# Self-attention block: the slots in which the cross-attention context is split into high and low parts during the main loop

A Trainium2 kernel in raw Bass, reviewed for correctness before it was run.

## The reference

~~~python
import numpy as np
import jax
import jax.numpy as jnp
def _softmax(x, axis=-1):
    return jax.nn.softmax(x, axis=axis)
def _gelu(x):
    return jax.nn.gelu(x, approximate=True)
def _silu(x):
    return jax.nn.silu(x)
def _sigmoid(x):
    return jax.nn.sigmoid(x)
def _layernorm(x, axis=-1, eps=1e-05):
    m = jnp.mean(x, axis=axis, keepdims=True)
    v = jnp.var(x, axis=axis, keepdims=True)
    return (x - m) / jnp.sqrt(v + eps)
def _scatter_add(tgt, idx, src, axis=0):
    return tgt.at[idx].add(src)
def _segment_sum(src, seg, n):
    return jax.ops.segment_sum(src, seg, n)
kernel_name = 'mk_decoder_postln_d1_seqx_r4_5496be'
def setup_inputs(seed: int=0):
    np.random.seed(seed)
    _w = jnp.asarray
    def _rec_inputs():
        import jax
        import jax.numpy as jnp
        _rk = jax.random.key(seed)
        x = -0.0003929 + 0.9999 * jax.random.normal(jax.random.fold_in(_rk, 1), (8, 112, 512), jnp.float32)
        _lenS = 112 - jax.random.randint(jax.random.fold_in(_rk, 7), (8,), 0, max(1, 112 // 4) + 1, jnp.int32)
        _lenS2 = 375 - jax.random.randint(jax.random.fold_in(_rk, 8), (8,), 0, max(1, 375 // 4) + 1, jnp.int32)
        _ctx_1024P = jax.random.normal(jax.random.fold_in(_rk, 11), (8, 16, 256), jnp.float32)
        _ctx_1024c = jax.random.dirichlet(jax.random.fold_in(_rk, 511), 0.3 * jnp.ones((16,), jnp.float32), (8, 375))
        _ctx_1024t = jnp.einsum('bsk,bkd->bsd', _ctx_1024c, _ctx_1024P)
        _ctx_1024t = _ctx_1024t * jax.lax.rsqrt(jnp.mean(jnp.square(_ctx_1024t)) + 1e-12) * 0.953939
        ctx_1024 = 0.000227908 + 0.99994 * (_ctx_1024t + 0.3 * jax.random.normal(jax.random.fold_in(_rk, 611), (8, 375, 256), jnp.float32))
        return (x, ctx_1024)
    x, ctx_1024 = _rec_inputs()
    def _L0_attn_setup():
        import jax, jax.numpy as jnp
        import numpy as np
        DIM = 512
        N_HEADS = 16
        HEAD_DIM = DIM // N_HEADS
        WINDOW = 64
        B, S = (2, 512)
        key = jax.random.key(seed)
        kx, kq, kk, kv, ko = jax.random.split(key, 5)
        bound = 1.0 / np.sqrt(DIM)
        x = jax.random.normal(kx, (B, S, DIM), dtype=jnp.float32)
        wq = jax.random.uniform(kq, (DIM, DIM), jnp.float32, -bound, bound)
        wk = jax.random.uniform(kk, (DIM, DIM), jnp.float32, -bound, bound)
        wv = jax.random.uniform(kv, (DIM, DIM), jnp.float32, -bound, bound)
        wo = jax.random.uniform(ko, (DIM, DIM), jnp.float32, -bound, bound)
        return {'x': x, 'wq': wq, 'wk': wk, 'wv': wv, 'wo': wo}
    _L0_attn_all = _L0_attn_setup()
    _L0_attn_in = {k: v for k, v in _L0_attn_all.items() if k in ('wq', 'wk', 'wv', 'wo')}
    del _L0_attn_all
    def _L0_xattn_setup():
        import jax, jax.numpy as jnp
        import numpy as np
        EPS = 1e-05
        def rmsnorm(x, g, eps=EPS):
            var = jnp.mean(jnp.square(x), axis=-1, keepdims=True)
            return x * jax.lax.rsqrt(var + eps) * g
        key = jax.random.key(seed)
        ks = jax.random.split(key, 8)
        B, Sq, Skv = (2, 1024, 128)
        dim, cdim, H, D = (512, 256, 16, 128)
        inner = H * D
        s = lambda f: 1.0 / np.sqrt(f)
        return {'hidden_states': jax.random.normal(ks[0], (B, Sq, dim), jnp.float32), 'encoder_hidden_states': jax.random.normal(ks[1], (B, Skv, cdim), jnp.float32), 'Wq': jax.random.normal(ks[2], (dim, inner), jnp.float32) * s(dim), 'Wk': jax.random.normal(ks[3], (cdim, inner), jnp.float32) * s(cdim), 'Wv': jax.random.normal(ks[4], (cdim, inner), jnp.float32) * s(cdim), 'Wo': jax.random.normal(ks[5], (inner, dim), jnp.float32) * s(inner), 'gq': jnp.ones((D,), jnp.float32), 'gk': jnp.ones((D,), jnp.float32)}
    _L0_xattn_all = _L0_xattn_setup()
    _L0_xattn_in = {k: v for k, v in _L0_xattn_all.items() if k in ('Wq', 'Wk', 'Wv', 'Wo', 'gq', 'gk')}
    del _L0_xattn_all
    def _L0_ffn_setup():
        import jax, jax.numpy as jnp
        import numpy as np
        TOPK = 2
        N_EXPERTS = 8
        ROUTE_SCALE = 1.0
        key = jax.random.key(seed)
        ks = jax.random.split(key, 7)
        B, T, C = (4, 512, 512)
        H = 352
        HS = 704
        E = N_EXPERTS
        s = 0.02
        return {'x': jax.random.normal(ks[0], (B, T, C), jnp.float32), 'gate_w': jax.random.normal(ks[1], (E, C), jnp.float32) * s, 'gate_bias': jnp.zeros((E,), jnp.float32), 'shared_gw': jax.random.normal(ks[2], (2 * HS, C), jnp.float32) * s, 'shared_dw': jax.random.normal(ks[3], (C, HS), jnp.float32) * s, 'up_w': jax.random.normal(ks[4], (E, 2 * H, C), jnp.float32) * s, 'down_w': jax.random.normal(ks[5], (E, C, H), jnp.float32) * s}
    _L0_ffn_all = _L0_ffn_setup()
    _L0_ffn_in = {k: v for k, v in _L0_ffn_all.items() if k in ('gate_w', 'gate_bias', 'shared_gw', 'shared_dw', 'up_w', 'down_w')}
    del _L0_ffn_all
    return {'x': x, 'ctx_1024': ctx_1024, 'L0_attn_wq': _L0_attn_in['wq'], 'L0_attn_wk': _L0_attn_in['wk'], 'L0_attn_wv': _L0_attn_in['wv'], 'L0_attn_wo': _L0_attn_in['wo'], 'L0_xattn_Wq': _L0_xattn_in['Wq'], 'L0_xattn_Wk': _L0_xattn_in['Wk'], 'L0_xattn_Wv': _L0_xattn_in['Wv'], 'L0_xattn_Wo': _L0_xattn_in['Wo'], 'L0_xattn_gq': _L0_xattn_in['gq'], 'L0_xattn_gk': _L0_xattn_in['gk'], 'L0_ffn_gate_w': _L0_ffn_in['gate_w'], 'L0_ffn_gate_bias': _L0_ffn_in['gate_bias'], 'L0_ffn_shared_gw': _L0_ffn_in['shared_gw'], 'L0_ffn_shared_dw': _L0_ffn_in['shared_dw'], 'L0_ffn_up_w': _L0_ffn_in['up_w'], 'L0_ffn_down_w': _L0_ffn_in['down_w']}
def reference(x, ctx_1024, L0_attn_wq, L0_attn_wk, L0_attn_wv, L0_attn_wo, L0_xattn_Wq, L0_xattn_Wk, L0_xattn_Wv, L0_xattn_Wo, L0_xattn_gq, L0_xattn_gk, L0_ffn_gate_w, L0_ffn_gate_bias, L0_ffn_shared_gw, L0_ffn_shared_dw, L0_ffn_up_w, L0_ffn_down_w):
    import jax
    import jax.numpy as jnp
    def _L0_attn_ref(x, wq, wk, wv, wo):
        import jax, jax.numpy as jnp
        import numpy as np
        DIM = 512
        N_HEADS = 16
        HEAD_DIM = DIM // N_HEADS
        WINDOW = 64
        B, S = (2, 512)
        b, s, d = x.shape
        scale = HEAD_DIM ** (-0.5)
        q = (x @ wq.T).reshape(b, s, N_HEADS, HEAD_DIM)
        k = (x @ wk.T).reshape(b, s, N_HEADS, HEAD_DIM)
        v = (x @ wv.T).reshape(b, s, N_HEADS, HEAD_DIM)
        scores = jnp.einsum('bihd,bjhd->bhij', q, k) * scale
        idx = jnp.arange(s)
        mask = idx[None, :] - idx[:, None] > WINDOW // 2
        scores = jnp.where(mask[None, None, :, :], -jnp.inf, scores)
        attn = jax.nn.softmax(scores, axis=-1)
        out = jnp.einsum('bhij,bjhd->bihd', attn, v).reshape(b, s, d)
        return out @ wo.T
    def _L0_xattn_ref(hidden_states, encoder_hidden_states, Wq, Wk, Wv, Wo, gq, gk):
        import jax, jax.numpy as jnp
        import numpy as np
        EPS = 1e-05
        def rmsnorm(x, g, eps=EPS):
            var = jnp.mean(jnp.square(x), axis=-1, keepdims=True)
            return x * jax.lax.rsqrt(var + eps) * g
        B, Sq, _ = hidden_states.shape
        Skv = encoder_hidden_states.shape[1]
        D = gq.shape[0]
        H = Wq.shape[1] // D
        scale = 1.0 / np.sqrt(D)
        q = (hidden_states @ Wq).reshape(B, Sq, H, D)
        k = (encoder_hidden_states @ Wk).reshape(B, Skv, H, D)
        v = (encoder_hidden_states @ Wv).reshape(B, Skv, H, D)
        q = rmsnorm(q, gq)
        k = rmsnorm(k, gk)
        scores = jnp.einsum('bqhd,bkhd->bhqk', q, k) * scale
        attn = jax.nn.softmax(scores, axis=-1)
        out = jnp.einsum('bhqk,bkhd->bqhd', attn, v)
        out = out.reshape(B, Sq, H * D)
        return out @ Wo
    def _L0_ffn_ref(x, gate_w, gate_bias, shared_gw, shared_dw, up_w, down_w):
        import jax, jax.numpy as jnp
        import numpy as np
        TOPK = 2
        N_EXPERTS = 8
        ROUTE_SCALE = 1.0
        B, T, C = x.shape
        xf = x.reshape(-1, C)
        yg = xf @ shared_gw.T
        y, g = jnp.split(yg, 2, axis=-1)
        shared = jax.nn.silu(g) * y @ shared_dw.T
        scores = jax.nn.sigmoid(xf @ gate_w.T)
        _, topk_idx = jax.lax.top_k(scores + gate_bias, TOPK)
        w = jnp.take_along_axis(scores, topk_idx, axis=-1)
        w = w / jnp.sum(w, axis=-1, keepdims=True) * ROUTE_SCALE
        out = jnp.zeros_like(xf)
        for e in range(N_EXPERTS):
            we = jnp.sum(jnp.where(topk_idx == e, w, 0.0), axis=-1)
            gu = xf @ up_w[e].T
            g_e, u_e = jnp.split(gu, 2, axis=-1)
            h = jax.nn.silu(g_e) * u_e
            out = out + h @ down_w[e].T * we[:, None]
        return (shared + out).reshape(B, T, C)
    x = _layernorm(x + _L0_attn_ref(x, L0_attn_wq, L0_attn_wk, L0_attn_wv, L0_attn_wo), axis=-1)
    x = _layernorm(x + _L0_xattn_ref(x, ctx_1024, L0_xattn_Wq, L0_xattn_Wk, L0_xattn_Wv, L0_xattn_Wo, L0_xattn_gq, L0_xattn_gk), axis=-1)
    x = _layernorm(x + _L0_ffn_ref(x, L0_ffn_gate_w, L0_ffn_gate_bias, L0_ffn_shared_gw, L0_ffn_shared_dw, L0_ffn_up_w, L0_ffn_down_w), axis=-1)
    return x
_drawn_inputs = setup_inputs
def setup_inputs(seed=0):
    import zlib
    import numpy as np
    out = dict(_drawn_inputs(seed))
    spreads = {'L0_xattn_gq': (1.0, 0.2), 'L0_xattn_gk': (1.0, 0.2), 'L0_ffn_gate_bias': (0.0, 0.318)}
    factors = {'L0_attn_wq': 3.611, 'L0_attn_wk': 3.188}
    for name, (base, spread) in spreads.items():
        noise = np.random.default_rng([zlib.crc32(name.encode()), seed]).standard_normal(out[name].shape)
        drawn = base * np.exp(spread * noise) if base else spread * noise
        out[name] = jnp.asarray(drawn.astype(out[name].dtype))
    for name, factor in factors.items():
        out[name] = (out[name] * factor).astype(out[name].dtype)
    return out
~~~

## The kernel before

This version deadlocked:

~~~text
DeadlockException: Deadlock detected!
simulate(): machine quiescent with 20 timeline(s) still parked — deadlock:
  core 0 I-1116: parked on SemWait { wait: SyncWait { sync_type: semaphore, id: 160, ant_name: Some("sa_oT_hi_done"), wait_mode: sem_ge_imm, wait_value: Some(22), wait_reg: None }, receive_overhead_ns: 7 }
  core 0 I-1118: parked on DeviceAcquire { device: Engine { engine: DVE, component: WAIT_STAGE }, role: OTHER, parts: DeviceParts { mask: 65535, mode: 0 } }
  core 0 I-1120: parked on DeviceAcquire { device: Engine { engine: DVE, component: WAIT_STAGE }, role: OTHER, parts: DeviceParts { mask: 65535, mode: 0 } }
  core 0 I-213: parked on SemWait { wait: SyncWait { sync_type: semaphore, id: 155, ant_name: Some("sa_inv_ready"), wait_mode: sem_ge_imm, wait_value: Some(24), wait_reg: None }, receive_overhead_ns: 35 }
  core 0 I-215: parked on DeviceAcquire { device: Engine { engine: Pool, component: WAIT_STAGE }, role: OTHER, parts: DeviceParts { mask: 65535, mode: 0 } }
  core 0 I-217: parked on DeviceAcquire { device: Engine { engine: Pool, component: WAIT_STAGE }, role: OTHER, parts: DeviceParts { mask: 65535, mode: 0 } }
  core 0 I-219: parked on DeviceAcquire { device: Engine { engine: Pool, component: WAIT_STAGE }, role: OTHER, parts: DeviceParts { mask: 65535, mode: 0 } }
  core 0 I-221: parked on DeviceAcquire { device: Engine { engine: Pool, component: WAIT_STAGE }, role: OTHER, parts: DeviceParts { mask: 65535, mode: 0 } }
[cut]
~~~

Parts that the change does not touch are left out, as marked.

~~~python
from contextlib import ExitStack
import concourse.bass as bass
from concourse import mybir
F32 = mybir.dt.float32
F32R = mybir.dt.float32r
U32 = mybir.dt.uint32
ALU = mybir.AluOpType
ACT = mybir.ActivationFunctionType
AX_X = mybir.AxisListType.X
P = 128
BANK = 512
B, T, D = 8, 112, 512
TOK = B * T
DC = D // P
HALF = B // 2
HT = HALF * T
LN_EPS = 1e-5
RMS_EPS = 1e-5
MASKED = -1.0e30
SA_HEADS, SA_DH, WINDOW = 16, 32, 64
QUAD = P // SA_DH
QUADS = SA_HEADS // QUAD
SA_SCALE = float(SA_DH) ** -0.5
XA_HEADS, XA_DH = 16, 128
KV, CD = 375, 256
CC = CD // P
KT_N = 3
KT = KV // KT_N
KVP = KV + 1
PAIRS = XA_HEADS // 2
PW = 2 * XA_DH
XA_SCALE = float(XA_DH) ** -0.5
EXPERTS, HID, SHARED = 8, 352, 704
UNITS_E = EXPERTS + SHARED // HID
HID_TILES = [(0, P), (P, P), (2 * P, HID - 2 * P)]
HC = len(HID_TILES)
UPS = 2 * HC
TILES = TOK // P
UNIT_W = DC * 2 * HID + HC * D
CHUNK = 2 * HID
SLOT_TILES = 2 * TOK // P + EXPERTS - 1
HPAD = HC * P
def hold(eng, sem, i, per, n):
    if isinstance(i, int) and i * per + n <= 0:
        return
    eng.wait_ge(sem, i * per + n)
def run_slots(eng, slot, head, lag, groups):
    for s in range(1, head):
        slot(s, 0)
    loops = groups - 1 - head // B
    with eng.Fori(0, loops) as i:
        for s in range(head, head + B):
            slot(s, i)
    for s in range(head + B * loops, lag + B * groups):
        slot(s, 0)
def round_high(pool, hi, raw, zero):
    zeros = zero[0:raw.shape[0], 0:1]
    if len(raw.shape) == 3:
        zeros = zeros.unsqueeze(2)
    return pool.tensor_tensor(hi, raw, zeros.broadcast_to(list(raw.shape)), ALU.add)
def three_products(pe, out, st_hi, st_lo, mv_hi, mv_lo, first, last):
    pe.matmul(out, st_hi, mv_hi, start=first, stop=False)
    pe.matmul(out, st_lo, mv_hi, start=False, stop=False)
    return pe.matmul(out, st_hi, mv_lo, start=False, stop=last)
def layer_norm_stages(env, sem, x, rows, tiles, groups=1):
    st, mv, rstd, half = env["ln_stats"], env["ln_mv"], env["ln_rstd"], env["neg_half"]
    ends = [tiles * (g + 1) // groups for g in range(groups)]
    def stat(dve, t):
        dve.bn_stats(st[0:rows, t, :], x[0:rows, t, :]).then_inc(sem["ln_stat"], 1)
        dve.wait_ge(sem["ln_stat"], t + 1)
        dve.bn_aggr(mv[0:rows, t, :], st[0:rows, t, :]).then_inc(sem["ln_mean"], 1)
    def power(pool, g):
        start, end = ([0] + ends)[g], ends[g]
        part = rstd[0:rows, start:end]
        pool.wait_ge(sem["ln_mean"], end)
        pool.tensor_scalar(part, mv[0:rows, start:end, 1], LN_EPS, None, ALU.add).then_inc(sem["ln_eps"], 1)
        pool.wait_ge(sem["ln_eps"], g + 1)
        pool.tensor_tensor(part, part, half[0:rows, start:end], ALU.pow).then_inc(sem["ln_pow"], 1)
    def apply(dve, t):
        dve.wait_ge(sem["ln_pow"], 1 + sum(t >= end for end in ends))
        dve.tensor_scalar(x[0:rows, t, :], x[0:rows, t, :], mv[0:rows, t, 0:1], rstd[0:rows, t:t + 1],
                          ALU.subtract, ALU.mult).then_inc(sem["ln_done"], 1)
    return stat, power, apply
def turn_stages(nc, env, sem, norm_done, banks):
    resid, hi, lo, ident = env["resid"], env["xT_hi"], env["xT_lo"], env["ident"]
    n = len(banks)
    views = [bank[:, 0:DC * P].rearrange("p (c t) -> p c t", c=DC) for bank in banks]
    def turn(pe, t):
        pe.wait_ge(norm_done, t + 1)
        if t >= n:
            pe.wait_ge(sem["turn_lo"], t - n + 1)
        for c in range(DC):
            mm = pe.transpose(banks[t % n][:, c * P:(c + 1) * P], resid[:, t, c * P:(c + 1) * P], ident[:])
        mm.then_inc(sem["turned"], 1)
    def high(act, t):
        act.wait_ge(sem["turned"], t + 1)
        act.copy(hi[:, :, t * P:(t + 1) * P], views[t % n]).then_inc(sem["turn_hi"], 1)
    def low(dve, t):
        dve.wait_ge(sem["turn_hi"], t + 1)
        dve.tensor_tensor(lo[:, :, t * P:(t + 1) * P], views[t % n], hi[:, :, t * P:(t + 1) * P].bitcast(F32),
                          ALU.subtract).then_inc(sem["turn_lo"], 1)
    return turn, high, low
LN_SEMS = ["ln_stat", "ln_mean", "ln_eps", "ln_pow", "ln_done"]
TURN_SEMS = ["turned", "turn_hi", "turn_lo"]
XA_FIRST_SEMS = """q_ready q_hi_done q_sq_done q_lo_done k_ready k_sq_done kss_done kms_done kinv_done khat_done nat_raw_0_loaded
    wq_loaded wk_loaded gains_loaded gain_ready wq_hi_done wq_lo_done wk_hi_done wk_lo_done""".split()
EX_FIRST_SEMS = """up_0_loaded down_0_loaded up_hi_done up_lo_v up_lo_g down_hi_done down_lo_done""".split()
LAND_CTX = 2 * CC * B * KV
LAND_XA = LAND_CTX + 2 * 512 + 3 * 1024 + 512
def land_views(nc):
    def views(user, wanted):
        with ExitStack() as es:
            return {n: es.enter_context(nc.sbuf_tensor(f"{user}_{n}", [P] + shape, dt))[:] for n, shape, dt in wanted}
    v = views("land_xa", [("ctx", [B, 2 * CC, KV], F32R), ("wk_raw", [CC, PW], F32),
                          ("wk_hi", [CC, PW], F32R), ("wk_lo", [CC, PW], F32R), ("wq_raw", [DC, PW], F32),
                          ("wq_hi", [DC, PW], F32R), ("wq_lo", [DC, PW], F32R)])
    v.update(views("land_sa", [("pad", [LAND_CTX], F32), ("w_raw", [2, 2, D], F32), ("wv_raw", [DC, D], F32)]))
    v.update(views("land_wv", [("half", [LAND_CTX // 2], F32), ("wv_hi", [DC, D], F32R), ("wv_lo", [DC, D], F32R)]))
    v.update(views("land_low", [("low_0", [UNIT_W], F32R)]))
    v.update(views("land_ex", [("raw_0", [UNIT_W], F32), ("up_hi", [DC, CHUNK], F32R), ("up_lo", [DC, CHUNK], F32R),
                               ("down_hi", [HC * D], F32R), ("down_lo", [HC * D], F32R), ("got", [6, D], F32)]))
    return v
FRONT = 2 * 2 * TOK + 2 * HT + 2 * KT_N * PW
def front_views(nc):
    wanted = [("qT_hi", [2, TOK], F32R), ("qT_lo", [2, TOK], F32R), ("q_sq", [2, HT], F32), ("k_sq", [KT_N * PW], F32),
              ("k_hat", [KT_N * PW], F32), ("kT_place", [2 * 2 * KVP], F32), ("nat_raw", [2, KT_N * CD], F32)]
    with ExitStack() as es:
        return {n: es.enter_context(nc.sbuf_tensor("front_" + n, [P] + shape, dt))[:] for n, shape, dt in wanted}
def expert_views(nc):
    F, E, NB = F32, EXPERTS, SLOT_TILES
    pad = 2 * 2 * TOK + 2 * HT + 2 * 2 * KVP + 2 * KT_N * PW - 2 * HC * TOK - 4 * HT
    front = [("h_hi", [HC, TOK], F32R), ("h_lo", [HC, TOK], F32R), ("silu_g", [2, HT], F), ("h_full", [2, HT], F), ("pad", [pad], F),
             ("y_sb", [2, D], F), ("gate_w", [DC, E], F), ("gate_b", [E], F), ("gate_hi", [DC, E], F32R), ("gate_lo", [DC, E], F32R),
             ("before", [P], F), ("every", [P], F), ("iota_e", [TILES, E], F), ("level", [E, TILES], F), ("upto", [E, E], F),
             ("iota_j", [NB, E], F)]
    blocks = [("x_nat", [2, D], F), ("xb_hi", [D], F32R), ("xb_lo", [D], F32R),
              ("h_blk", [HPAD], F), ("hT", [HPAD], F), ("logitsT", [TOK], F), ("score", [TILES, E], F), ("chosen", [TILES, E], F),
              ("onehot", [2, TILES, E], F), ("weighed", [2, TILES, E], F), ("picked", [TILES, E], F), ("slot_of", [TILES, E], F),
              ("top_v", [TILES, 8], F), ("top_i", [TILES, 8], U32), ("top_f", [TILES, 8], F), ("top_w", [2, TILES], F),
              ("total", [2, TILES], F), ("mix", [2, TILES], F), ("over", [E, TILES], F), ("run", [E, E], F), ("n_tiles", [E], F),
              ("ends", [E], F), ("starts", [E], F), ("passed", [NB, E], F), ("owner_f", [NB], F), ("owner", [NB], U32),
              ("slots_f", [2 * TILES], F), ("slots", [2 * TILES], U32)]
    v = {}
    for raw, dt in (("raw", F32), ("low", F32R)):
        with ExitStack() as es:
            for n, shape, kind in front + [(raw, [2, UNIT_W], dt)] + blocks:
                part = es.enter_context(nc.sbuf_tensor(f"ex_{raw}_{n}", [P] + shape, kind))[:]
                v.setdefault(n, part)
            for n, shape in (("gu_ps", [2, 2, BANK]), ("et_ps", [2, BANK]), ("ey_ps", [2, BANK])):
                v.setdefault(n, es.enter_context(nc.psum_tensor(f"ex_{raw}_{n}", [P] + shape, F32))[:])
    v["logitsT"] = v["logitsT"][0:E]
    return v
def self_attention(nc, env, xT, x, ctxT, wvT, w_quads, w_pairs, ctx_nat, gains):
    N = QUADS * B
    LOWEST = -3.0e38
    resid, xT_hi, xT_lo, ident = env["resid"], env["xT_hi"], env["xT_lo"], env["ident"]
    ctx, wv_hi, wv_lo = env["ctx"], env["wv_hi"], env["wv_lo"]
    SPAN = HALF + 1
    with ExitStack() as es:
        def sb(name, shape, dt=F32):
            return es.enter_context(nc.sbuf_tensor("sa_" + name, shape, dt))
        def ps(name, shape):
            return es.enter_context(nc.psum_tensor("sa_" + name, shape, F32))
        qT, kT = sb("qT", [P, QUADS, TOK]), sb("kT", [P, QUADS, TOK])
        mask = sb("mask", [P, QUAD, T])
        masked = sb("masked", [P, 2, QUAD, T])
        V = sb("V", [P, 3, D])
        xT_raw = sb("xT_raw", [P, DC, TOK])
        wv_raw, w_raw = env["wv_raw"], env["w_raw"]
        qk_hi, qk_lo = sb("qk_hi", [P, 2, 2, D], F32R), sb("qk_lo", [P, 2, 2, D], F32R)
        probs = sb("probs", [P, 3, QUAD, T])
        probsT = sb("probsT", [P, 2, QUAD * T])
        oT_hi, oT_lo = sb("oT_hi", [P, QUADS, SPAN * T], F32R), sb("oT_lo", [P, QUADS, SPAN * T], F32R)
        row_max = sb("row_max", [P, 2, QUAD])
        row_sum, inv_sum = sb("row_sum", [P, 2, QUAD]), sb("inv_sum", [P, 2, QUAD])
        scores_ps = ps("scores_ps", [P, QUAD, BANK])
        probsT_ps = ps("probsT_ps", [P, BANK])
        o_ps = ps("o_ps", [P, BANK])
        y_ps = ps("y_ps", [P, BANK])
        proj_ps = ps("proj_ps", [P, BANK])
        names = """x_loaded ctx_loaded wo_loaded xT_hi_done xT_lo_done wv_hi_done wv_lo_done consts_set ctx_hi_done ctx_lo_done
            wo_hi_done wo_lo_done v_ready v_copied proj_ready proj_copied scores_ready max_ready shifted_done
            sum_ready exp_done inv_ready probs_done probsT_ready probsT_copied o_ready oT_hi_done oT_lo_done y_ready
            y_added""".split() + LN_SEMS + TURN_SEMS
        names += [f"{w}_{what}" for w in ("wq", "wk") for what in ("0_loaded", "1_loaded", "hi_done", "lo_done")]
        names += [f"{array}_{c}_loaded" for array in ("wv", "xT") for c in range(DC)]
        sem = {n: es.enter_context(nc.semaphore("sa_" + n)) for n in names}
        first = env["xa_first"]
        st, mv, rstd, half = env["ln_stats"], env["ln_mv"], env["ln_rstd"], env["neg_half"]
        turn, turn_high, turn_low = turn_stages(nc, env, sem, sem["ln_done"], [proj_ps])
        block = es.enter_context(nc.Block())
        k_view = scores_ps[0:KT, 1:1 + KT_N, 0:PW]
        q_view = [scores_ps[:, 0, 0:HT], probsT_ps[:, 0:HT]]
        qT_hi, qT_lo, q_sq, k_sq, k_hat = (env[n] for n in "qT_hi qT_lo q_sq k_sq k_hat".split())
        ctx_raw = xT_raw[:].rearrange("p c t -> p (c t)")[:, 0:CC * HALF * KV].rearrange("p (c t) -> p c t", c=CC)
        wo_raw = wv_raw
        WHICH = {"wq": 0, "wk": 1}
        PROJ = [(0, 0, 0), (0, 0, 1), (0, 1, 0), (0, 1, 1), (1, 0, 0), (1, 0, 1), (1, 1, 0), (2, 0, 0), (2, 0, 1), (1, 1, 1),
                (2, 1, 0), (2, 1, 1), (3, 0, 0), (3, 0, 1), (3, 1, 0), (3, 1, 1)]
        PROJ_SLOTS = {0: (4, 7), 1: (7, 10), 2: (10, 15), 3: (15, 16)}
        ctx_slots = {7: 0, 11: 1, 15: 2, 19: 3, 23: 4, 27: 5}
        wo_slots = {3: 0, 4: 1, 5: 2, 6: 3}
        def wait(eng, name, n):
            if n > 0:
                eng.wait_ge(sem[name], n)
        def proj_done(q, g):
            return max(PROJ.index((q, g, 0)), PROJ.index((q, g, 1))) + 1
        def all_proj(q):
            return max(n for n, (quad, _, _) in enumerate(PROJ) if quad == q) + 1
        def proj_bank(n):
            return (proj_ps, y_ps)[n % 2]
        def copies_in(s):
            first, last = PROJ_SLOTS.get(s - 1, (0, 0))
            late = [last - 1] if last > first else []
            first, last = PROJ_SLOTS.get(s, (0, 0))
            return late, list(range(first, last - 1))
        def wo_part(buf, q):
            return buf[:, q // 2, q % 2, :]
        def places(buf, q, b):
            view = buf[:, q, :].rearrange("p (r t) -> p r t", t=T)
            if b == HALF:
                return view[:, 0:SPAN:HALF, :]
            at = b % HALF
            return view[:, at:at + 1, :]
        def o_copies(u):
            n = 2 if u // QUADS == HALF else 1
            return o_ps[:, 0:T].unsqueeze(1).broadcast_to([P, n, T])
        def tile_cols(t):
            at = t * P - (HALF * T if t >= HALF else 0)
            return slice(at, at + P)
        def ends_tile(u):
            b, q = divmod(u, QUADS)
            return b - 1 if q == QUADS - 1 and 1 <= b < B else None
        def values_in(s):
            if s == QUADS:
                return 1, range(DC)
            if QUADS < s <= QUADS + 2:
                return 2, (2 * (s - QUADS) - 2, 2 * (s - QUADS) - 1)
            b, part = divmod(s + QUADS + 1, QUADS)
            return (b, ((0,), (1, 2), (3,))[part]) if 3 <= b < B and part < 3 else None
        def ctx_part(k):
            half, b = divmod(k, HALF)
            return ctx_raw[:, :, b * KV:(b + 1) * KV], half
        @block.sync
        def _(sp):
            def load_w(w, q):
                wait(sp, w + "_lo_done", q - 1)
                sp.dma_start(w_raw[:, q % 2, WHICH[w], :], w_quads[q, :, WHICH[w], :]).then_inc(sem[f"{w}_{q % 2}_loaded"], 16)
            load_w("wq", 0)
            load_w("wk", 0)
            for c in range(DC):
                sp.dma_start(xT_raw[:, c, :], xT[:, c, :]).then_inc(sem[f"xT_{c}_loaded"], 16)
            for c in range(DC):
                sp.dma_start(wv_raw[:, c, :], wvT[:, c, :]).then_inc(sem[f"wv_{c}_loaded"], 16)
            load_w("wq", 1)
            load_w("wk", 1)
            load_w("wq", 2)
            load_w("wk", 2)
            load_w("wq", 3)
            load_w("wk", 3)
            sp.wait_ge(sem["wv_lo_done"], DC)
            sp.dma_start(wo_raw, w_quads[:, :, 2, :].rearrange("q p n -> p q n")).then_inc(sem["wo_loaded"], 16)
            sp.dma_start(resid[:], x).then_inc(sem["x_loaded"], 16)
            sp.wait_ge(sem["xT_lo_done"], 2 * DC)
            sp.dma_start(ctx_raw, ctxT[:, :, 0:HALF * KV]).then_inc(sem["ctx_loaded"], 16)
            sp.wait_ge(sem["wo_lo_done"], QUADS)
            sp.dma_start(env["wk_raw"].rearrange("p a n -> p (a n)"), w_pairs[0, :, 4 * PW:6 * PW]).then_inc(first["wk_loaded"], 16)
            sp.dma_start(env["wq_raw"].rearrange("p a n -> p (a n)"), w_pairs[0, :, 0:4 * PW]).then_inc(first["wq_loaded"], 16)
            sp.dma_start(env["gain_in"][:], gains).then_inc(first["gains_loaded"], 16)
            sp.wait_ge(sem["ctx_lo_done"], HALF)
            sp.dma_start(ctx_raw, ctxT[:, :, HALF * KV:B * KV]).then_inc(sem["ctx_loaded"], 16)
            sp.wait_ge(sem["exp_done"], N)
            sp.dma_start(env["nat_raw"][0:KT, 0], ctx_nat[0, :, 0, :]).then_inc(first["nat_raw_0_loaded"], 16)
        @block.gpsimd
        def _(pool):
            pool.memset(ident[:], 0.0).then_inc(sem["consts_set"], 1)
            pool.memset(mask[:], 0.0).then_inc(sem["consts_set"], 1)
            pool.memset(env["neg_half"][:], -0.5).then_inc(sem["consts_set"], 1)
            pool.memset(env["ones"][:], 1.0).then_inc(sem["consts_set"], 1)
            pool.memset(env["zero"][:], 0.0).then_inc(sem["consts_set"], 1)
            pool.memset(env["sum_eps"][:], XA_DH * RMS_EPS).then_inc(sem["consts_set"], 1)
            pool.wait_ge(sem["consts_set"], 6)
            pool.affine_select(out=ident[:], in_=ident[:], compare_op=ALU.not_equal, fill=1.0, base=0,
                               pattern=[[-1, P]], channel_multiplier=1).then_inc(sem["consts_set"], 1)
            pool.affine_select(out=mask[0:T], in_=mask[0:T], compare_op=ALU.is_ge, fill=MASKED, base=WINDOW // 2,
                               pattern=[[0, QUAD], [-1, T]], channel_multiplier=1).then_inc(sem["consts_set"], 1)
            def power(t):
                part = rstd[:, t:t + 1]
                wait(pool, "ln_mean", t + 1)
                pool.tensor_scalar(part, mv[:, t:t + 1, 1], LN_EPS, None, ALU.add).then_inc(sem["ln_eps"], 1)
                wait(pool, "ln_eps", t + 1)
                pool.tensor_tensor(part, part, half[:, t:t + 1], ALU.pow).then_inc(sem["ln_pow"], 1)
            def scaled(u):
                wait(pool, "inv_ready", u + 1)
                pool.tensor_tensor(probs[0:T, u % 3], probs[0:T, u % 3],
                                   inv_sum[0:T, u % 2, :].unsqueeze(2).broadcast_to([T, QUAD, T]),
                                   ALU.mult).then_inc(sem["probs_done"], 1)
            def weights_low(w):
                pool.wait_ge(first[w + "_hi_done"], 1)
                pool.tensor_tensor(env[w + "_lo"], env[w + "_raw"], env[w + "_hi"].bitcast(F32),
                                   ALU.subtract).then_inc(first[w + "_lo_done"], 1)
            for s in range(N):
                u = s - 2
                if u >= 0:
                    scaled(u)
                t = ends_tile(s - 6)
                if t is not None:
                    power(t)
                u = s
                wait(pool, "max_ready", QUAD * (u + 1))
                pool.tensor_tensor(masked[0:T, u % 2], masked[0:T, u % 2],
                                   row_max[0:T, u % 2, :].unsqueeze(2).broadcast_to([T, QUAD, T]),
                                   ALU.subtract).then_inc(sem["shifted_done"], 1)
                if s == 19:
                    weights_low("wk")
                if s == 23:
                    weights_low("wq")
                if s == 25:
                    pool.wait_ge(first["gains_loaded"], 16)
                    pool.tensor_scalar(env["gain"][:], env["gain_in"][:, 0:1], env["gain_in"][:, 1:2], XA_SCALE * XA_DH, ALU.mult,
                                       ALU.mult).then_inc(first["gain_ready"], 1)
            scaled(N - 2)
            scaled(N - 1)
            power(TILES - 2)
            pool.wait_ge(first["kss_done"], 1)
            pool.tensor_tensor(env["k_ms"][0:KT, :], env["k_ss"][0:KT, :], env["sum_eps"][0:KT, :],
                               ALU.add).then_inc(first["kms_done"], 1)
            pool.wait_ge(first["kms_done"], 1)
            pool.tensor_tensor(env["k_inv"][0:KT, :], env["k_ms"][0:KT, :], half[0:KT, 0:2 * KT_N],
                               ALU.pow).then_inc(first["kinv_done"], 1)
            power(TILES - 1)
            wait(pool, "ln_done", TILES)
            for k in (6, 7):
                part, _ = ctx_part(k)
                wait(pool, "ctx_hi_done", k + 1)
                pool.tensor_tensor(ctx[:, k, CC:2 * CC, :], part, ctx[:, k, 0:CC, :].bitcast(F32),
                                   ALU.subtract).then_inc(sem["ctx_lo_done"], 1)
        @block.scalar
        def _(act):
            def split_hi(w, q):
                wait(act, f"{w}_{q % 2}_loaded", 16 * (q // 2 + 1))
                if q >= 2:
                    wait(act, "proj_ready", all_proj(q - 2))
                act.copy(qk_hi[:, q % 2, WHICH[w], :], w_raw[:, q % 2, WHICH[w], :]).then_inc(sem[w + "_hi_done"], 1)
            def copy_projection(n):
                q, g, k = PROJ[n]
                wait(act, "proj_ready", n + 1)
                src = scores_ps[:, n, 0:HT] if q == 0 else proj_bank(n)[:, 0:HT]
                act.copy((qT, kT)[k][:, q, g * HT:(g + 1) * HT], src).then_inc(sem["proj_copied"], 1)
            def copy_values(b):
                wait(act, "v_ready", b + 1)
                wait(act, "o_ready", QUADS * (b - 2))
                act.copy(V[0:T, b % 3, :], proj_ps[0:T, :]).then_inc(sem["v_copied"], 1)
            split_hi("wq", 0)
            split_hi("wk", 0)
            for c in range(DC):
                wait(act, f"xT_{c}_loaded", 16)
                for g in range(2):
                    cols = slice(g * HT, (g + 1) * HT)
                    act.copy(xT_hi[:, c, cols], xT_raw[:, c, cols]).then_inc(sem["xT_hi_done"], 1)
            for c in range(DC):
                wait(act, f"wv_{c}_loaded", 16)
                act.copy(wv_hi[:, c, :], wv_raw[:, c, :]).then_inc(sem["wv_hi_done"], 1)
            split_hi("wq", 1)
            split_hi("wk", 1)
            for n in range(4):
                copy_projection(n)
            copy_values(0)
            split_hi("wq", 2)
            split_hi("wk", 2)
            def exponentials(u):
                wait(act, "shifted_done", u + 1)
                wait(act, "probsT_ready", u - 2)
                act.activation(probs[0:T, u % 3], masked[0:T, u % 2], ACT.Exp, scale=SA_SCALE).then_inc(sem["exp_done"], 1)
            def outputs_high(u):
                b, q = divmod(u, QUADS)
                wait(act, "o_ready", u + 1)
                if b >= HALF:
                    wait(act, "y_ready", QUADS * (b - 3) + q - 3)
                act.copy(places(oT_hi, q, b), o_copies(u)).then_inc(sem["oT_hi_done"], 1)
            def copy_probsT(u):
                wait(act, "probsT_ready", u + 1)
                wait(act, "o_ready", u - 1)
                act.copy(probsT[0:T, u % 2, :], probsT_ps[0:T, 0:QUAD * T]).then_inc(sem["probsT_copied"], 1)
            def context_high(k):
                part, g = ctx_part(k)
                wait(act, "ctx_loaded", 16 * (g + 1))
                if g == 1:
                    wait(act, "v_ready", B)
                act.copy(ctx[:, k, 0:CC, :], part).then_inc(sem["ctx_hi_done"], 1)
            def queries_out(h):
                act.wait_ge(first["q_ready"], h + 1)
                act.activation(qT_hi[:, h, 0:HT], q_view[h], ACT.Copy, scale=env["gain"][:, 0:1]).then_inc(first["q_hi_done"], 1)
                act.activation(q_sq[:, h, :], q_view[h], ACT.Square).then_inc(first["q_sq_done"], 1)
            for s in range(N):
                late, early = copies_in(s)
                for n in late:
                    copy_projection(n)
                if s == 2:
                    split_hi("wq", 3)
                    split_hi("wk", 3)
# ... lines 402 to 414 left out
                if made is not None and made[1][-1] == DC - 1:
                    copy_values(made[0])
                if s in ctx_slots:
                    context_high(ctx_slots[s])
                if s in (17, 21):
                    w = "wk" if s == 17 else "wq"
# ... lines 421 to 443 left out
        def _(dve):
# ... lines 445 to 500 left out
            for s in range(N):
# ... lines 502 to 531 left out
                if t is not None:
                    add_output(t)
                if s - 1 in ctx_slots:
                    context_low(ctx_slots[s - 1])
            sums(N - 1)
            outputs_low(N - 3)
# ... lines 538 to 688 left out
def cross_and_experts(nc, env, w_pairs, ctx_nat, ctx_split, gateT, gate_bias, w_units, sorted_x, sorted_y, out, ended):
    LAG, HEAD = 5, B + 4
    N = PAIRS * B
    E, NB = EXPERTS, SLOT_TILES
    UNIT_A, UNIT_B = EXPERTS, EXPERTS + 1
    LAST_U = NB + 1
    RING = 3
# ... lines 696 to 699 left out
    with ExitStack() as es:
        def sb(name, shape, dt=F32):
            return es.enter_context(nc.sbuf_tensor("xa_" + name, shape, dt))
        def ps(name, shape):
            return es.enter_context(nc.psum_tensor("xa_" + name, shape, F32))
# ... lines 705 to 749 left out
        sem = {n: es.enter_context(nc.semaphore("xa_" + n)) for n in names}
# ... lines 751 to 759 left out
        xs = {n: es.enter_context(nc.semaphore("ex_" + n)) for n in names_x + LN_SEMS}
        xs.update(env["ex_first"])
        out_stat, out_power, out_apply = layer_norm_stages(env, xs, resid, P, TILES, groups=TILES)
        GATHERS = 2 * TILES
        UP, DOWN = slice(0, DC * CHUNK), slice(DC * CHUNK, UNIT_W)
# ... lines 765 to 768 left out
        SPARE = (LAST_U - 2) % RING
        def got_at(n):
            return got[:, n, :] if n < 6 else raw[SPARE][:, (n - 6) * D:(n - 5) * D]
        CLEARS = NB // 3
# ... lines 773 to 1816 left out
def decoder_layer(nc, xT, x, ctxT, ctx_nat, wvT, w_quads, w_pairs, gains, gateT, gate_bias, w_units, out):
    sorted_x = nc.dram_tensor("sorted_x", (SLOT_TILES * P, D), F32, kind="Internal").ap()
    sorted_y = nc.dram_tensor("sorted_y", (SLOT_TILES * P, D), F32, kind="Internal").ap()
    ctx_split = nc.dram_tensor("ctx_split", (B // 2, KT, 2, 2, KT_N * CD), F32, kind="Internal").ap()
    with ExitStack() as es:
        def sb(name, shape, dt=F32):
            return es.enter_context(nc.sbuf_tensor(name, shape, dt))
# ... lines 1824 to 1841 left out
        for group, wanted in (("cross_norm", LN_SEMS + TURN_SEMS), ("xa_first", XA_FIRST_SEMS), ("ex_first", EX_FIRST_SEMS)):
            env[group] = {n: es.enter_context(nc.semaphore(f"{group}_{n}")) for n in wanted}
        ended = self_attention(nc, env, xT, x, ctxT, wvT, w_quads, w_pairs, ctx_nat, gains)
        cross_and_experts(nc, env, w_pairs, ctx_nat, ctx_split, gateT, gate_bias, w_units, sorted_x, sorted_y, out, ended)
def kernel(**inputs):
# ... lines 1847 to 1890 left out
    aps = [nc.dram_tensor(k, v.shape, mybir.dt.from_np(v.dtype), kind="ExternalInput").ap() for k, v in arrays.items()]
    out = nc.dram_tensor("out", (B, T, D), F32, kind="ExternalOutput").ap()
# ... lines 1893 to 1896 left out
~~~

## The change

While self-attention runs its 32 slots, the scalar and vector engines also split the cross-attention context into high and low float32r parts, one batch at a time, so that cross-attention can start at once. Batches 0 to 3 come from the first half-load of the context. Batches 4 and 5 come from the second, and their destination is the storage that held the split value weights. This version handles batches 4 and 5 in slots 27 and 29, after the last value projection has been made, and leaves batches 6 and 7 for the tail.

~~~diff
--- before.py
+++ after.py
@@ -197,9 +197,9 @@
         WHICH = {"wq": 0, "wk": 1}
         PROJ = [(0, 0, 0), (0, 0, 1), (0, 1, 0), (0, 1, 1), (1, 0, 0), (1, 0, 1), (1, 1, 0), (2, 0, 0), (2, 0, 1), (1, 1, 1),
                 (2, 1, 0), (2, 1, 1), (3, 0, 0), (3, 0, 1), (3, 1, 0), (3, 1, 1)]
         PROJ_SLOTS = {0: (4, 7), 1: (7, 10), 2: (10, 15), 3: (15, 16)}
-        ctx_slots = {7: 0, 11: 1, 15: 2, 19: 3, 23: 4, 27: 5}
+        ctx_slots = {7: 0, 11: 1, 15: 2, 19: 3, 27: 4, 29: 5}
         wo_slots = {3: 0, 4: 1, 5: 2, 6: 3}
         def wait(eng, name, n):
             if n > 0:
                 eng.wait_ge(sem[name], n)
~~~

## The check

The check is the build for the chip, then a run in the instruction-level simulator with its race detector on. The run must end, and the outputs must be finite and agree with the reference within bounds. The ways it can end:

A. it passes
B. a data race: two accesses to the same memory (SBUF, PSUM or DRAM) that nothing orders, a PSUM bank conflict among them
C. a semaphore race: a wait that different increments can meet, or an increment or clear that is not ordered with a wait and can change what the wait sees
D. deadlock or hang: instructions wait on each other for ever, whether the build finds the cycle, the simulator stops, or the run times out
E. NaN or inf turns up in an output or on the way
F. wrong values: finite, but they differ from the reference by more than the check allows
G. a read of memory that was never written or still holds another tile's data, or an access out of bounds
H. the build refuses the kernel: no space, an operand or instruction that the hardware rules do not allow, or a check of the builder such as low-precision accumulation
I. the chip stops the program with an error

## The review, before the run

**What the earlier stop says.** DVE waits for `sa_oT_hi_done` 22 and Pool for `sa_inv_ready` 24, so both sit near slots 24 and 25 and starve behind ACT. The old table put `context_high(4)` in ACT slot 23. `ctx_part(4)` gives `g == 1`, so the call executes `wait(act, "v_ready", B)`, a wait for 8.

`values_in(s)` uses `divmod(s + QUADS + 1, QUADS)`, so batch 7 is made in slots 23, 24 and 25, and its last part falls in slot 25. PE reaches slot 25 only if ACT keeps feeding it. ACT in slot 23 was therefore waiting on a later slot of PE. That closes the cycle and matches the parked waits.

**Is `v_ready` 8 reachable at slot 27?** In slot 25 `made[1][-1] == DC - 1` holds, so ACT runs `copy_values(7)`, which itself does `wait(act, "v_ready", b + 1)`, also 8. ACT cannot reach slot 27 without having passed that value. The wait in `context_high(4)` then adds no dependency. The same holds at slot 29.

**Is `ctx_loaded` 32 reachable?** SP issues the second load after `sp.wait_ge(sem["ctx_lo_done"], HALF)`. The fourth increment is `context_low(3)`, in DVE slot 20, because 19 is still in the table. SP's earlier `wo_lo_done` wait depends on slots 3 to 6. The `exp_done` wait for N stands after the load. Nothing here needs ACT past slot 27.

**DVE pairing.** `if s - 1 in ctx_slots` fires at s = 28 and s = 30, both inside `range(N)` with N = 32, so neither low part is dropped. Each comes one slot after its high part, the same distance as the accepted pairs such as 19 and 20.

**Counts.** `ctx_hi_done` rises in order k = 0 to 5 in the loop. Pool's waits for 7 and 8 expect k = 6 and 7 in the tail, in left-out ACT lines. `ctx_lo_done` gets six increments from DVE and two from Pool.

Pool's two follow `scaled(N - 1)`, which needs `inv_ready` 32 from `sums(N - 1)`. That call stands after DVE's loop, hence after `context_low(5)`. The moved increments stay ordered before Pool's.

**Aliasing.** `land_wv` starts `wv_hi` at 6000 and ends `wv_lo` at 10096 words. Each context batch takes 1500 words, so batch 4 starts at 6000 and batches 4 to 6 cover the old weights. ACT writes there only after `v_ready` 8, so every PE read of those weights is over. DVE follows through `ctx_hi_done`. Moving later cannot weaken this.

**Source reuse.** `ctx_raw` (3000 words) lies in `xT_raw` (3584). The second load waits for four low parts, each of which follows its high part, so no reader of the first half remains. The two loads on `ctx_loaded` never overlap, so the full counts of 16 and 32 are sound. The Trainium skill's page "DMA: Bandwidth & Descriptors" says only the full count shows that the data has landed.

**Other work in slots 27 to 30.** `values_in(27)` and `values_in(29)` give no batch. The weight splits sit at 17 and 21, and Pool's lows at 19 and 23. `nat_raw` waits for all 32 exponentials and is not affected.

**Numerics and shapes.** The operations and operands are the same, and only their place in the program moves.

**Least trusted place.** The tail of ACT, DVE and PE is not shown, and the earlier version stopped before reaching slots 26 to 31 and everything after. A second cycle there, such as `proj_ps` shared between values and `turn`, or an ordering gap in the handover to cross-attention, would appear only now. No visible line points to one.

Chances: A 77%, B 7%, C 2%, D 8%, E 1%, F 3%, G 1%, H 1%, I 0%.

Forecast: A

## The result

The version passed the check. It also gave the right result on a Trainium2 chip.

## Why

**What the pair of runs decides.** The two versions differ only in `ctx_slots`. With `23: 4, 27: 5` the run deadlocked; with `27: 4, 29: 5` it passed and was right on the chip. So the places of batches 4 and 5 decide.

**The cycle that was removed.** `ctx_part(4)` gives half 1, so `context_high(4)` runs `wait(act, "v_ready", B)`, a wait for 8. `values_in` gives batch 7 in slots 23 (28 = 7·4 + 0), 24 and 25.

In code order, the old ACT wait stands in slot 23, before ACT's work for slots 24 and 25. The last part of batch 7 stands in slot 25. ACT, the waiter, thus needed something two slots ahead of itself, and the engine that makes it needs ACT's later output.

The parked lines fit. Pool waits for `sa_inv_ready` 24, which is `scaled(23)` in its slot 25. DVE waits for `sa_oT_hi_done` 22, which ACT increments in `outputs_high`. The printed list is cut before any ACT or PE line that could be named, so that last link is inferred.

**Why slot 27 is safe.** In slot 25, `made[1][-1] == DC - 1` holds (`made` is set in left-out lines and is read here as `values_in(s)`), so ACT runs `copy_values(7)`, whose `wait(act, "v_ready", b + 1)` is also 8. ACT has met that value before slot 27, so the wait in `context_high(4)` can no longer block. Slot 24 would still put the wait before that point; whether it would close the cycle again is not shown (not run; PE's lines are left out).

**Why the storage may be overwritten.** `wv_hi` and `wv_lo` lie at words 6000 to 10096, behind `half` of 6000 words. At 1500 words a batch, batch 4 starts at 6000. The `v_ready` wait orders ACT's write after the last value product. Removing the wait would also have broken the cycle, but nothing in `context_high` itself would then have ordered the write in slot 23 after the value products still to come in slots 23 to 25 (not run).

**Why the source is there.** ACT also waits for `ctx_loaded` 32. SP issues the second load after `sp.wait_ge(sem["ctx_lo_done"], HALF)`. The fourth increment comes from `context_low(3)` in DVE slot 20, because `19: 3` was kept. No printed line on this path needs ACT's slot 27 or later; DVE's own waits up to slot 20 are in left-out lines. Had batch 3 been moved past slot 27, ACT would have waited there for a load that depended on its own later copy.

**Why no low part is lost.** DVE runs `context_low` where `s - 1 in ctx_slots`, here at 28 and 30, both inside `range(N)` with N = 32. A key of 31 would need s = 32, which the loop never reaches, so that low part would not be made in the loop (not run).

**Counts.** ACT's high parts still come in the order k = 0 to 5, so Pool's `wait(pool, "ctx_hi_done", k + 1)` for 7 and 8 keeps its meaning.

**What is not settled.** The evidence does not show whether slot 25 or 26 would also have worked, nor what the later slots cost in time.

## On a chip

The simulated run had one set of timings, and the engines on a chip may interleave otherwise; for this version the chip run also gave the right result, which still does not show every interleaving. That the order holds whatever the timing rests on the code's semaphore waits, and for the two context loads on the Trainium skill's page "DMA: Bandwidth & Descriptors", by which a full count means landed data.

## The review in hindsight

The review was right, and one step decided it: "ACT cannot reach slot 27 without having passed that value." It got there by working `values_in` out to slots 23, 24 and 25 for batch 7. It then saw that `copy_values(7)` waits for the same `v_ready` 8 and stands in slot 25.

It also checked the other wait in the same function, `ctx_loaded` 32, back to `context_low(3)` in DVE slot 20. It checked the end of the table against `range(N)` as well. Those were two other ways in which a later slot could have failed.

Its reading of the earlier stop, that ACT was held in slot 23, was drawn from the waits of Pool and DVE, since the printed list names no ACT wait. The run agrees with it.

## What to carry to other kernels

When a step is moved to another slot of a software pipeline, list every wait inside it and work out the slot in which each awaited count is produced; none may lie beyond what the waiter has already fed. A wait cannot block where the same engine has already passed an equal wait earlier in its own order and the semaphore is not lowered or cleared in between. Check the far end too: a partner that runs one slot later on another engine must still fall inside the loop or be done after it. When a wait that protects reused storage causes a deadlock, move the step past the last reader and keep the wait.
